# Causal multi-head attention gated by a top-two mixture of experts, plus residual

A Trainium2 kernel in raw Bass, and a series of changes to it. Each change is traced through the code, then its result is given.

The kernel normalises the input, projects it to queries, keys and values, and runs causal attention over four groups of four heads, with the exact row maximum of each query computed in a separate pass. The first three groups run in an `Fori` loop that interleaves the maxima of the next group. The expert layer runs between that loop and the last group's attention, and `Final` combines both results with the residual. PE fills `psS`, `psM` and `psO`, ACT exponentiates and evacuates, DVE takes maxima, Pool splits the maxima and scatters rows, and SP moves tiles through DRAM. Nothing is ordered across engines except by the counted semaphores in the code.

## The inputs

The reference program's inputs, by name, type and shape:

~~~text
L0_attn_x: float32 [1, 2048, 128]
L0_attn_w_qkv: float32 [3, 16, 8, 128]
L0_attn_w_o: float32 [128, 128]
L0_ffn_gate_w: float32 [8, 128]
L0_ffn_w1: float32 [8, 512, 128]
L0_ffn_w2: float32 [8, 128, 512]
L0_ffn_w3: float32 [8, 512, 128]
~~~

## The kernel

This version passes the check below. Parts that the changes do not touch are left out, as marked.

~~~python
from contextlib import ExitStack
import concourse.bass as bass
from concourse import mybir
F32 = mybir.dt.float32
BF16 = mybir.dt.bfloat16
U32 = mybir.dt.uint32
I32 = mybir.dt.int32
ALU = mybir.AluOpType
ACT = mybir.ActivationFunctionType
AX = mybir.AxisListType
P = 128
T = 2048
NT = T // P
D = 128
H = 16
DK = D // H
HG = 4
NG = H // HG
CW = 512
NC = T // CW
TC = CW // P
NPART = 3
SK = NPART * NPART * DK
SKM = SK + NPART
VW = 2 * DK
E = 8
F = 512
FC = F // P
MT = (2 * T + E * (P - 1)) // P
NEG = -3.0e38
EPS = 1e-5
JITTER2 = 2.0 * 0.01
SCALE = DK ** -0.5
UNITS = [(c, j) for c in range(NC) for j in range(TC * (c + 1))]
UNIT_AT = {u: q for q, u in enumerate(UNITS)}
NU = len(UNITS)
NPAIR = 2 * NU
def unit_columns(c, j):
    first = P * max(0, j - TC * c)
    return first, CW - first
# ... lines 41 to 51 left out
ITEMS = max_items()
NI = len(ITEMS)
TURN_AT = {it[1]: n for n, it in enumerate(ITEMS) if it[0] == "turn"}
LAST_BLOCK = {s: max(n for n, it in enumerate(ITEMS) if it[0] == "block" and it[1] // TC == s) for s in range(NC)}
def block_width(i, c):
    return CW if c < i // TC else P * (i % TC + 1)
def item_cost(it):
    return block_width(it[1], it[2]) + 60 if it[0] == "block" else 60
def max_share():
# ... lines 61 to 71 left out
SHARE = max_share()
def build(nc, x, wqkvT, woT, gateT, w1T, w3T, w2T, out):
    ctx = ExitStack()
    with ctx:
        def sb(name, shape, dt=F32):
            return ctx.enter_context(nc.sbuf_tensor(name, shape, dt))
        def sem(name):
            return ctx.enter_context(nc.semaphore(name))
        qparts = nc.dram_tensor("qparts", [NPART, DK, H, T], BF16, kind="Internal").ap()
        kparts = nc.dram_tensor("kparts", [NPART, DK, H, T], BF16, kind="Internal").ap()
        mparts = nc.dram_tensor("mparts", [NPART, H, T], BF16, kind="Internal").ap()
        vones = nc.dram_tensor("vones", [P, NT, H, VW], F32, kind="Internal").ap()
        attn_raw = nc.dram_tensor("attn_raw", [H, VW, T], F32, kind="Internal").ap()
        slot_x = nc.dram_tensor("slot_x", [MT * P, D], F32, kind="Internal").ap()
        slot_y = nc.dram_tensor("slot_y", [MT * P, D], F32, kind="Internal").ap()
        psS = ctx.enter_context(nc.psum_tensor("psS", [P, 4, CW], F32))
        psM = ctx.enter_context(nc.psum_tensor("psM", [P, 3, CW], F32))
        psO = ctx.enter_context(nc.psum_tensor("psO", [P, CW], F32))
        X = sb("X", [P, NT, D])
# ... lines 91 to 99 left out
        mv = sb("mv", [P, NT, 2])
        var_eps = sb("var_eps", [P, NT])
        minus_half = sb("minus_half", [P, TC])
        rstd = sb("rstd", [P, NT])
        ident = sb("ident", [P, P])
        identb = sb("identb", [P, P], BF16)
        behind = sb("behind", [P, P], BF16)
        before = sb("before", [P, P])
        ones = sb("ones", [P, P])
        causal = sb("causal", [P, CW])
        Vp = sb("Vp", [P, NT, H, VW])
        rest = sb("rest", [P, 2, CW])
        QA = sb("QA", [P, HG, T], BF16)
        KA = sb("KA", [P, HG, T], BF16)
        QB = sb("QB", [P, HG, T], BF16)
        KB = sb("KB", [P, HG, T], BF16)
        QP = QB[:, 0:NPART, :]
        KP = KB[:, 0:NPART, :]
        zeros = QA[:, :, :].rearrange("p h n -> p (h n)").bitcast(F32)[:, 0:MT * D // 3]
        VA = sb("VA", [P, NT, HG, VW])
# ... lines 120 to 154 left out
        va_in = [sem(f"va_in{p}") for p in range(NC)]
        m_mm = sem("m_mm")
        m_red = sem("m_red")
        m_full = sem("m_full")
        m_cut = sem("m_cut")
        m_chain = sem("m_chain")
        m_out = sem("m_out")
        d_passed, p_passed, l_passed = sem("d_passed"), sem("p_passed"), sem("l_passed")
        s_mm = sem("s_mm")
        s_exp = sem("s_exp")
        o_mm = sem("o_mm")
        o_row = sem("o_row")
        o_out = sem("o_out")
        route = Route(nc, sb, sem, zeros)
        ffn = Ffn(nc, sb, sem, probs[:, :, :, :].rearrange("p b h n -> p (b h) n"))
        fin = Final(nc, sem, QB, KB, Vp)
        def group(g):
            return bass.ds(g * HG, HG)
        block = ctx.enter_context(nc.Block())
        @block.sync
        def _(sp):
# ... lines 176 to 187 left out
            def load_m(g, p, done):
                sp.dma_start(QA[SK:SKM, :, p * CW:(p + 1) * CW],
                             mparts[:, group(g), p * CW:(p + 1) * CW]).then_inc(done, 16)
            def load_v(g, p):
                sp.dma_start(VA[:, p * TC:(p + 1) * TC, :, :].rearrange("p j h w -> p j (h w)"),
                             vones[:, p * TC:(p + 1) * TC, group(g), :].rearrange("p j h w -> p j (h w)")
                             ).then_inc(va_in[p], 16)
            def store_m(g, s):
                for a in range(NPART):
                    sp.dma_start(mparts[a, group(g), s * CW:(s + 1) * CW].rearrange("h (i n) -> h i n", n=P),
                                 mturn[a * HG * TC:(a + 1) * HG * TC, s, :]).then_inc(m_out, 16)
            orow4 = [orow[32 * h:32 * h + VW, :, :] for h in range(HG)]
            def store_o(g, c):
                for h in range(HG):
                    sp.dma_start(attn_raw[bass.ds(g * HG + h, 1), :, c * CW:(c + 1) * CW].rearrange("a w n -> (a w) n"),
                                 orow4[h][:, c, :]).then_inc(o_out, 16)
            sp.sem_inc(o_out, 1)
            for k in range(NC):
                sp.dma_start(X[:, TC * k:TC * (k + 1), :],
                             x[k * CW:(k + 1) * CW, :].rearrange("(i p) d -> p i d", p=P)).then_inc(x_in[k], 16)
            sp.wait_ge(route.zeroed, 1)
            for k in range(3):
                sp.dma_start(slot_x.rearrange("(p r) d -> p (r d)", p=P)[:, k * MT * D // 3:(k + 1) * MT * D // 3],
                             route.zeros[:, :]).then_inc(route.filled, 16)
            for k in range(NC):
                for w, (src, dst) in enumerate(((KP, kparts), (QP, qparts))):
# ... lines 214 to 223 left out
            sp.wait_ge(vones_out, 16)
            sp.wait_ge(route.filled, 48)
            sp.wait_ge(kset, 1)
            for p in range(NC):
# ... lines 228 to 230 left out
            for s in range(NC):
                sp.wait_ge(m_red, TURN_AT[s] + 1)
                store_m(0, s)
                sp.wait_ge(m_mm, LAST_BLOCK[s] + 1)
                load_q(QB, 1, s, qb_in[s])
                sp.wait_ge(m_out, 16 * NPART * (s + 1))
# ... lines 237 to 239 left out
            with sp.Fori(0, NG - 1) as g:
                nxt = (g + 2) % NG
                for c in range(NC):
                    if c == NC - 1:
                        for p in range(NC - 1):
                            q = UNIT_AT[(c, TC * p + TC - 1)]
                            sp.wait_ge(s_mm, NPAIR * g + 2 * q + 2)
                            load_k(KA, g + 1, p, ka_in[p])
                            sp.wait_ge(o_mm, NU * g + q + 1)
                            load_v(g + 1, p)
                    sp.wait_ge(m_red, NI * (g + 1) + TURN_AT[c] + 1)
                    store_m(g + 1, c)
                    sp.wait_ge(m_mm, NI * (g + 1) + LAST_BLOCK[c] + 1)
                    load_q(QB, nxt, c, qb_in[c])
                    if c == NC - 1:
                        for p in range(NC):
                            load_k(KB, nxt, p, kb_in[p])
                    q = UNIT_AT[(c, TC * c + TC - 1)]
                    sp.wait_ge(s_mm, NPAIR * g + 2 * q + 2)
                    if c == NC - 1:
                        load_k(KA, g + 1, c, ka_in[c])
                    load_q(QA, g + 1, c, qa_in[c])
                    sp.wait_ge(m_out, (16 * NPART * NC) * (g + 1) + 16 * NPART * (c + 1))
                    load_m(g + 1, c, qa_in[c])
                    sp.wait_ge(o_row, NC * g + c + 2)
                    store_o(g, c)
                    if c == NC - 1:
                        load_v(g + 1, c)
            ffn.sp(sp, slot_x, slot_y, route)
            for c in range(NC):
                sp.wait_ge(o_row, NC * (NG - 1) + c + 2)
                store_o(NG - 1, c)
            sp.wait_ge(o_out, 16 * H * NC + 1)
            fin.sp(sp, attn_raw, out)
        @block.gpsimd
        def _(pool):
            nc.gpsimd.memset(ident[:, :], 0.0).then_inc(cst, 1)
            nc.gpsimd.memset(ones[:, :], 1.0).then_inc(cst, 1)
            nc.gpsimd.memset(causal[:, :], 0.0).then_inc(cst, 1)
            nc.gpsimd.memset(minus_half[:, :], -0.5).then_inc(cst, 1)
            pool.wait_ge(cst, 4)
            nc.gpsimd.affine_select(out=ident[:, :], in_=ident[:, :], compare_op=ALU.not_equal, fill=1.0,
                                    base=0, pattern=[[-1, P]], channel_multiplier=1).then_inc(cst, 1)
            nc.gpsimd.affine_select(out=before[:, :], in_=ones[:, :], compare_op=ALU.is_gt, fill=0.0,
                                    base=0, pattern=[[1, P]], channel_multiplier=-1).then_inc(cst, 1)
            nc.gpsimd.affine_select(out=causal[:, CW - P:], in_=causal[:, CW - P:], compare_op=ALU.is_ge, fill=NEG,
                                    base=0, pattern=[[-1, P]], channel_multiplier=1).then_inc(cst, 1)
            pool.wait_ge(cst, 5)
            nc.gpsimd.tensor_copy(identb[:, :], ident[:, :]).then_inc(cst, 1)
            nc.gpsimd.memset(behind[:, :], 0.0).then_inc(cst, 1)
            pool.wait_ge(cst, 9)
            nc.gpsimd.affine_select(out=behind[:, :], in_=behind[:, :], compare_op=ALU.is_ge, fill=NEG,
                                    base=0, pattern=[[1, P]], channel_multiplier=-1).then_inc(cst, 1)
            for k in range(NC):
                pool.wait_ge(var_ok, k + 1)
                nc.gpsimd.tensor_tensor(rstd[:, TC * k:TC * k + TC], var_eps[:, TC * k:TC * k + TC],
                                        minus_half[:, 0:TC], ALU.pow).then_inc(rstd_ok, 1)
            route.pool_constants(pool)
            for n in range(2 * NC):
                dst = (KP, QP)[n % 2]
                pool.wait_ge(p2_ok, n + 1)
                cols = slice(n // 2 * CW, n // 2 * CW + CW)
                nc.gpsimd.tensor_tensor(dst[:, 2, cols], rest[:, n % 2, :], dst[:, 1, cols],
                                        ALU.subtract).then_inc(p3_ok, 1)
            pool.wait_ge(p3_ok, 2 * NC)
            nc.gpsimd.memset(KA[64:96, :, :], -1.0).then_inc(kset, 1)
            pool.wait_ge(kset, 1)
            def cut_maxima(gm, s):
                wait_apart(pool, m_full, gm * NC + s + 1, l_passed)
                nc.gpsimd.tensor_copy(msplit[:, s, 0, :], mfull[:, s, :]).then_inc(m_chain, 1)
                pool.wait_ge(m_chain, gm * (3 * NC) + 3 * s + 1)
                nc.gpsimd.tensor_tensor(mrest[:, s, :], mfull[:, s, :], msplit[:, s, 0, :],
                                        ALU.subtract).then_inc(m_chain, 1)
                wait_apart(pool, m_chain, gm * (3 * NC) + 3 * s + 2, l_passed)
                nc.gpsimd.tensor_copy(msplit[:, s, 1, :], mrest[:, s, :]).then_inc(m_chain, 1)
                pool.wait_ge(m_chain, gm * (3 * NC) + 3 * s + 3)
                nc.gpsimd.tensor_tensor(msplit[:, s, 2, :], mrest[:, s, :], msplit[:, s, 1, :],
                                        ALU.subtract).then_inc(m_cut, 1)
            route.pool_slots(pool)
            n = 0
            for s, upto in enumerate((4, 12, 22, 2 * NT)):
                while n < upto:
                    route.scatter(pool, xn, slot_x, n)
                    n += 1
                cut_maxima(0, s)
            with pool.Fori(0, NG - 1) as g:
                for s in range(NC):
                    cut_maxima(g + 1, s)
            ffn.pool(pool)
            for p in range(NC):
                pool.wait_ge(qb_in[p], 144 * (NG + 1))
                pool.wait_ge(kb_in[p], 48 * (NG + 1))
            for n in range(2 * NT):
                fin.gather(pool, route, slot_y, n)
        @block.scalar
        def _(act):
            act.sem_inc(o_row, 1)
            act.dma_start(wqkv_sb[:, :], wqkvT).then_inc(w_in, 16)
            act.dma_start(gate_sb[:, :], gateT).then_inc(w_in, 16)
            act.dma_start(wo_sb[:, :], woT).then_inc(w_in, 16)
            act.dma_start(W1[:, :].rearrange("p (e f) -> p e f", e=E), w1T.rearrange("e p f -> p e f")).then_inc(ew_in, 16)
            act.dma_start(W3[:, :].rearrange("p (e f) -> p e f", e=E), w3T.rearrange("e p f -> p e f")).then_inc(ew_in, 16)
            for e in range(E):
                act.dma_start(W2[:, e * FC * D:(e + 1) * FC * D].rearrange("p (c d) -> p c d", c=FC),
                              w2T[e].rearrange("(c p) d -> p c d", p=P)).then_inc(ew_in, 16)
            for k in range(NC):
                act.wait_ge(xt_ps, k + 1)
                nc.scalar.activation(xnT[:, k * CW:(k + 1) * CW], psS[:, k, :], ACT.Copy).then_inc(xt_ok, 1)
            act.wait_ge(v_set, 1)
            for n in range(2 * NC):
# ... lines 350 to 355 left out
                if n % 2:
                    k = n // 2
                    act.wait_ge(v_ps, k + 1)
                    nc.scalar.activation(Vp[:, k * TC:(k + 1) * TC, :, 0:DK],
                                         psS[:, k, :].rearrange("p (j h w) -> p j h w", j=TC, h=H),
                                         ACT.Copy).then_inc(v_ok, 1)
            route.act(act)
            def evacuate(g, c):
                act.wait_ge(o_mm, g * NU + UNIT_AT[(c, TC * c + TC - 1)] + 1)
                act.wait_ge(o_out, g * (16 * HG * NC) + 1)
                nc.scalar.activation(orow[:, c, :], psO[:, :], ACT.Copy).then_inc(o_row, 1)
            def exps(g):
                for q, (c, j) in enumerate(UNITS):
                    first, w = unit_columns(c, j)
                    for p in range(2):
                        act.wait_ge(s_mm, g * NPAIR + 2 * q + p + 1)
                        if p == 0 and q >= 2:
                            act.wait_ge(o_mm, g * NU + q - 1)
                        nc.scalar.activation(probs[:, q % 2, 2 * p:2 * p + 2, 0:w], psS[:, 2 * p:2 * p + 2, 0:w],
                                             ACT.Exp, scale=SCALE).then_inc(s_exp, 1)
                        if p == 0 and j == 0 and c > 0:
                            evacuate(g, c - 1)
                evacuate(g, NC - 1)
            with act.Fori(0, NG - 1) as g:
                exps(g)
            ffn.act(act, psS, psM)
# ... lines 382 to 384 left out
        def _(dve):
# ... lines 386 to 393 left out
            for k in range(NC):
# ... lines 395 to 404 left out
                for i in range(TC * k, TC * k + TC):
                    last = nc.vector.tensor_scalar(xn[:, i, :], X[:, i, :], mv[:, i, 0:1], rstd[:, i:i + 1],
                                                   ALU.subtract, ALU.mult)
                last.then_inc(xn_ok, 1)
            for n in range(2 * NC):
                dst = (KP, QP)[n % 2]
# ... lines 411 to 414 left out
                nc.vector.tensor_tensor(rest[:, n % 2, :], psM[:, n % 3, :], dst[:, 0, cols],
                                        ALU.subtract).then_inc(r1_ok, 1)
            dve.wait_ge(lg_ps, 1)
            route.dve(dve, link, psO)
            def max_item(gm, n):
                it = ITEMS[n]
                if ITEMS[n][0] == "block" and ITEMS[n][2] == ITEMS[n][1] // TC:
                    wait_apart(dve, m_mm, gm * NI + n + 1, d_passed)
                else:
                    dve.wait_ge(m_mm, gm * NI + n + 1)
                if it[0] == "turn":
                    dve.wait_ge(m_out, gm * (16 * NPART * NC))
                    nc.vector.tensor_copy(mturn[:, it[1], :], psM[:, n % 3, :].bitcast(BF16)[0:NPART * HG * TC, 0:P]
                                          ).then_inc(m_red, 1)
                    return
                _, i, c, h = it
                w = block_width(i, c)
                if c < i // TC:
                    nc.vector.tensor_reduce(out=mpart[:, h, i, c:c + 1], in_=psM[:, n % 3, :], axis=AX.X,
                                            op=ALU.max).then_inc(m_red, 1)
                else:
                    nc.vector.tensor_tensor_reduce(
                        out=junk[:, n % 3, 0:w], in0=psM[:, n % 3, 0:w], in1=causal[:, CW - w:], scale=1.0, scalar=NEG,
                        op0=ALU.add, op1=ALU.max, accum_out=mpart[:, h, i, c:c + 1]).then_inc(m_red, 1)
                if n in LAST_BLOCK.values():
                    s = i // TC
                    dve.wait_ge(m_red, gm * NI + n + 1)
                    nc.vector.tensor_reduce(out=mfull[:, s, :].rearrange("p (h i) -> p h i", h=HG),
                                            in_=mpart[:, :, s * TC:(s + 1) * TC, :], axis=AX.X,
                                            op=ALU.max).then_inc(m_full, 1)
            dve.wait_ge(cst, 7)
            for n in range(NI):
                max_item(0, n)
            with dve.Fori(0, NG - 1) as g:
                for n in range(NI):
                    max_item(g + 1, n)
            ffn.dve(dve, psS, psM, psO)
            fin.dve(dve, link, route, psS, X)
        @block.tensor
        def _(pe):
            pe.wait_ge(cst, 10)
            for k in range(NC):
                pe.wait_ge(xn_ok, k + 1)
                for i in range(TC):
                    last = nc.tensor.transpose(psS[:, k, i * P:(i + 1) * P], xn[:, k * TC + i, :], ident[:, :])
                last.then_inc(xt_ps, 1)
            pe.wait_ge(w_in, 48)
            for k in range(NC):
                pe.wait_ge(xt_ok, k + 1)
                for w in range(2):
# ... lines 465 to 467 left out
                    nc.tensor.matmul(psM[:, n % 3, :], wqkv_sb[:, (1 - w) * D:(2 - w) * D],
                                     xnT[:, k * CW:(k + 1) * CW], start=True, stop=True).then_inc(qk_ps, 1)
                for i in range(TC):
                    last = nc.tensor.matmul(psS[:, k, i * D:(i + 1) * D], xnT[:, k * CW + i * P:k * CW + (i + 1) * P],
                                            wqkv_sb[:, 2 * D:3 * D], start=True, stop=True)
                last.then_inc(v_ps, 1)
            for i in range(NT):
                last = nc.tensor.matmul(psO[:, i * E:(i + 1) * E], xnT[:, i * P:(i + 1) * P], gate_sb[:, :],
                                        start=True, stop=True)
            last.then_inc(lg_ps, 1)
            route.pe(pe, psO, before, ones)
            def max_item(gm, n):
                it = ITEMS[n]
                if n >= 3:
                    pe.wait_ge(m_red, gm * NI + n - 2)
                elif not (isinstance(gm, int) and gm == 0):
                    pe.wait_ge(m_red, gm * NI)
                if it[0] == "turn":
                    wait_apart(pe, m_cut, gm * NC + it[1] + 1, p_passed)
                    nc.tensor.transpose(psM[:, n % 3, :].bitcast(BF16)[0:NPART * HG * TC, 0:P],
                                        msplit[:, it[1], :, :].rearrange("p a m -> p (a m)"), identb[:, :]
                                        ).then_inc(m_mm, 1)
                    return
                _, i, c, h = it
                if i % TC == 0 and h == 0:
                    if c == 0:
                        pe.wait_ge(qb_in[i // TC], gm * (16 * 9) + 16 * 9)
                    if c == i // TC:
                        pe.wait_ge(kb_in[c], gm * 48 + 48)
                w = block_width(i, c)
                nc.tensor.matmul(psM[:, n % 3, 0:w], QB[0:SK, h, i * P:(i + 1) * P], KB[0:SK, h, c * CW:c * CW + w],
                                 start=True, stop=True).then_inc(m_mm, 1)
            def scores(g, q, p):
                c, j = UNITS[q]
                first, w = unit_columns(c, j)
                if q >= 1:
                    pe.wait_ge(s_exp, g * NPAIR + 2 * q + p - 1)
                if j == 0 and p == 0:
                    pe.wait_ge(qa_in[c], g * 160 + 160)
                if j == TC * c and p == 0:
                    pe.wait_ge(ka_in[c], g * 48 + 48)
                for u in range(2):
                    h = 2 * p + u
                    last = nc.tensor.matmul(psS[:, h, 0:w], KA[0:SKM, h, j * P:(j + 1) * P],
                                            QA[0:SKM, h, c * CW + first:(c + 1) * CW],
                                            start=True, stop=j < TC * c)
                    if j >= TC * c:
                        last = nc.tensor.matmul(psS[:, h, 0:P], identb[:, :], behind[:, :], start=False, stop=True)
                last.then_inc(s_mm, 1)
            def weigh(g, q):
                c, j = UNITS[q]
                first, w = unit_columns(c, j)
                pe.wait_ge(s_exp, g * NPAIR + 2 * q + 2)
                if j == TC * c:
                    pe.wait_ge(va_in[c], g * 16 + 16)
                if j == 0:
                    pe.wait_ge(o_row, g * NC + c + 1)
                for h in range(HG):
                    last = nc.tensor.matmul(psO[32 * h:32 * h + VW, first:CW], VA[:, j, h, :], probs[:, q % 2, h, 0:w],
                                            start=(j == 0), stop=(j == TC * c + TC - 1))
                last.then_inc(o_mm, 1)
            def attention(g, with_max):
                for q in range(NU):
                    n0, n1 = SHARE[q] if with_max else (0, 0)
                    mid = n0 + (n1 - n0) // 2
                    scores(g, q, 0)
                    for n in range(n0, mid):
                        max_item(g + 1, n)
                    if q:
                        weigh(g, q - 1)
                    scores(g, q, 1)
                    for n in range(mid, n1):
                        max_item(g + 1, n)
                weigh(g, NU - 1)
            pe.wait_ge(v_ok, NC)
            pe.wait_ge(o_zero, 1)
            for n in range(NI):
                max_item(0, n)
            with pe.Fori(0, NG - 1) as g:
                attention(g, True)
            pe.wait_ge(o_row, NC * (NG - 1) + 1)
            pe.wait_ge(m_red, NI * NG)
            pe.wait_ge(ew_in, 16 * (2 + E))
            ffn.pe(pe, ident, psS, psM, psO, W1, W3, W2, route)
            attention(NG - 1, False)
            fin.pe(pe, psS, wo_sb)
def wait_apart(eng, sem, value, passed):
    eng.wait_ge(sem, value)
    if not isinstance(value, int):
        eng.sem_inc(passed, 1)
class Route:
    def __init__(self, nc, sb, sem, zeros):
        self.nc = nc
        self.zeros = zeros
        t = lambda name, dt=F32: sb("rt_" + name, [P, NT, E], dt)
        self.L, self.L2, self.oh1, self.oh2, self.oh = t("L"), t("L2"), t("oh1"), t("oh2"), t("oh")
        self.key, self.absl, self.d1, self.d2 = t("key"), t("absl"), t("d1"), t("d2")
        self.fac, self.keep, self.e1, self.e2 = t("fac"), t("keep"), t("e1"), t("e2")
        self.desc = sb("rt_desc", [P, E])
        self.m1, self.m2, self.k1, self.k2 = (sb(f"rt_{n}", [P, NT]) for n in ("m1", "m2", "k1", "k2"))
        self.s1, self.s2, self.w1, self.w2 = (sb(f"rt_{n}", [P, NT]) for n in ("s1", "s2", "w1", "w2"))
        self.cum = [sb(f"rt_cum{b}", [P, 8 + NT, E]) for b in range(2)]
        self.pre = t("pre")
        self.tot = t("tot")
        self.slot = t("slot")
        self.over = sb("rt_over", [P, E, NT])
        self.steps = sb("rt_steps", [P, NT])
        self.tiles = [sb(f"rt_tiles{b}", [P, 4 + E]) for b in range(2)]
        self.ntile = sb("rt_ntile", [P, E])
        self.base = sb("rt_base", [P, E])
        self.sf = [sb(f"rt_sf{b}", [P, NT]) for b in range(2)]
        self.si = [sb(f"rt_si{b}", [P, NT], I32) for b in range(2)]
        self.tau = sb("rt_tau", [P, MT])
        self.tcmp = sb("rt_tcmp", [P, MT, E - 1])
        self.texp = sb("rt_texp", [P, MT])
        self.tile_expert = sb("rt_tile_expert", [P, MT], I32)
        self.zeroed = sem("rt_zeroed")
        self.filled = sem("rt_filled")
        self.cst = sem("rt_cst")
        self.d_ok = sem("rt_d_ok")
        self.e_ok = sem("rt_e_ok")
        self.oh_ok = sem("rt_oh_ok")
        self.pre_ps = sem("rt_pre_ps")
        self.slots_ok = sem("rt_slots_ok")
        self.scattered = sem("rt_scattered")
    def pool_constants(self, pool):
        nc = self.nc
        nc.gpsimd.memset(self.zeros[:, :], 0.0).then_inc(self.zeroed, 1)
        nc.gpsimd.iota(self.desc[:, :], [[-1, E]], base=E, channel_multiplier=0,
                       allow_small_or_imprecise_dtypes=True).then_inc(self.cst, 1)
        nc.gpsimd.iota(self.steps[:, :], [[P, NT]], base=0, channel_multiplier=0,
                       allow_small_or_imprecise_dtypes=True).then_inc(self.cst, 1)
        nc.gpsimd.iota(self.tau[:, :], [[1, MT]], base=0, channel_multiplier=0,
                       allow_small_or_imprecise_dtypes=True).then_inc(self.cst, 1)
    def act(self, act):
        act.wait_ge(self.d_ok, 1)
        self.nc.scalar.activation(self.e1[:, :, :], self.d1[:, :, :], ACT.Exp, scale=-1.0).then_inc(self.e_ok, 1)
        act.wait_ge(self.d_ok, 2)
        self.nc.scalar.activation(self.e2[:, :, :], self.d2[:, :, :], ACT.Exp, scale=-1.0).then_inc(self.e_ok, 1)
    def pe(self, pe, psO, before, ones):
        nc = self.nc
        pe.wait_ge(self.oh_ok, 1)
        ohf = self.oh[:, :, :].rearrange("p i e -> p (i e)")
        nc.tensor.matmul(psO[:, 128:256], before[:, :], ohf, start=True, stop=True)
        nc.tensor.matmul(psO[:, 256:384], ones[:, :], ohf, start=True, stop=True).then_inc(self.pre_ps, 1)
    def dve(self, dve, link, psO):
        nc = self.nc
        v = nc.vector
        A = lambda t: t[:, :, :]
        over_e = lambda t: t[:, :].unsqueeze(2).to_broadcast([P, NT, E])
        desc = self.desc[:, :].unsqueeze(1).to_broadcast([P, NT, E])
        dve.wait_ge(self.cst, 3)
        for t in (*self.cum, *self.tiles):
            last = v.memset(t[...] if False else (t[:, :, :] if len(t.shape) == 3 else t[:, :]), 0.0)
# ... lines 622 to 637 left out
        link(v.tensor_tensor(A(self.key), over_e(self.m2), A(self.L), ALU.subtract))
        v.tensor_scalar(A(self.d2), A(self.key), 0.0, None, ALU.max).then_inc(self.d_ok, 1)
        link(v.tensor_tensor(A(self.fac), A(self.absl), over_e(self.m1), ALU.max))
        link(v.scalar_tensor_tensor(out=A(self.keep), in0=A(self.fac), scalar=JITTER2, in1=A(self.d1),
# ... lines 642 to 686 left out
        v.tensor_copy(self.tile_expert[:, :], self.texp[:, :]).then_inc(self.slots_ok, 1)
    def pool_slots(self, pool):
        pool.wait_ge(self.slots_ok, 3)
        pool.wait_ge(self.filled, 48)
    def scatter(self, pool, xn, slot_x, n):
        i, b = n // 2, n % 2
        pool.indirect_dma_start(
            out=slot_x, out_offset=bass.IndirectOffsetOnAxis(ap=self.si[b][:, i:i + 1].bitcast(U32), axis=0),
            in_=xn[:, i, :], in_offset=None).then_inc(self.scattered, 16)
class Ffn:
    STEPS = MT + 3
    FIRST, BODY = 6, 6
    AHEAD = 2
    def __init__(self, nc, sb, sem, probs):
        self.nc = nc
        self.xg = sb("ff_xg", [P, 3, D])
        self.xT = sb("ff_xT", [P, 2, P])
        self.sg = probs[:, 0:2, :]
        self.hh = probs[:, 2:4, :]
        self.hT = probs[:, 4:6, :]
        self.y = sb("ff_y", [P, 3, D])
        self.x_in = [sem(f"ff_x_in{u}") for u in range(3)]
        self.y_out = [sem(f"ff_y_out{u}") for u in range(3)]
        self.t_mm = sem("ff_t_mm")
        self.t_ok = sem("ff_t_ok")
        self.u1_mm = sem("ff_u1_mm")
        self.u3_mm = sem("ff_u3_mm")
        self.g_ok = sem("ff_g_ok")
        self.h_ok = sem("ff_h_ok")
        self.ht_mm = sem("ff_ht_mm")
        self.ht_ok = sem("ff_ht_ok")
        self.y_mm = sem("ff_y_mm")
        self.y_ok = sem("ff_y_ok")
    def steps(self, eng, step):
        for s in range(self.FIRST):
            step(s, s, s // 3)
# ... lines 723 to 730 left out
    def live(s, lag):
        return not isinstance(s, int) or 0 <= s - lag < MT
    @staticmethod
    def wait(eng, sem, value):
        if not isinstance(value, int) or value > 0:
            eng.wait_ge(sem, value)
    def sp(self, sp, slot_x, slot_y, route):
        sp.wait_ge(route.scattered, 16 * 2 * NT)
        def load(s, v, k):
            if isinstance(s, int):
                if s >= MT:
                    return
                if s >= 3:
                    sp.wait_ge(self.t_mm, s - 2)
                src = slot_x[s * P:(s + 1) * P, :]
            else:
                sp.wait_ge(self.t_mm, s - 2)
                src = slot_x[bass.ds(s * P, P), :]
            sp.dma_start(self.xg[:, v % 3, :], src).then_inc(self.x_in[v % 3], 16)
        def step(s, v, k):
            load(s + self.AHEAD, v + self.AHEAD, k)
            if self.live(s, 3):
                sp.wait_ge(self.y_ok, s - 2)
                dst = slot_y[(s - 3) * P:(s - 2) * P, :] if isinstance(s, int) else slot_y[bass.ds((s - 3) * P, P), :]
                sp.dma_start(dst, self.y[:, v % 3, :]).then_inc(self.y_out[v % 3], 16)
        for s in range(self.AHEAD):
            load(s, s, 0)
        self.steps(sp, step)
    def pe(self, pe, ident, psS, psM, psO, W1, W3, W2, route):
        nc = self.nc
        def weights(tau):
            at = route.tile_expert[0:1, tau:tau + 1] if isinstance(tau, int) else route.tile_expert[0:1, bass.ds(tau, 1)]
            return pe.value_load(at, min_val=0, max_val=E - 1)
        def step(s, v, k):
            if self.live(s, 0):
                pe.wait_ge(self.x_in[v % 3], k * 16 + 16)
                self.wait(pe, self.t_ok, s)
                nc.tensor.transpose(psM[:, 2, 0:P], self.xg[:, v % 3, :], ident[:, :]).then_inc(self.t_mm, 1)
            if self.live(s, 1):
                b = (v - 1) % 2
                e = weights(s - 1)
                pe.wait_ge(self.t_ok, s)
                self.wait(pe, self.h_ok, s - 2)
                nc.tensor.matmul(psS[:, 2 * b, :], self.xT[:, b, :], W1[:, bass.ds(e * F, F)],
                                 start=True, stop=True).then_inc(self.u1_mm, 1)
                nc.tensor.matmul(psS[:, 2 * b + 1, :], self.xT[:, b, :], W3[:, bass.ds(e * F, F)],
                                 start=True, stop=True).then_inc(self.u3_mm, 1)
            if self.live(s, 2):
                b = (v - 2) % 2
                pe.wait_ge(self.h_ok, s - 1)
                self.wait(pe, self.ht_ok, s - 3)
                for c in range(FC):
                    last = nc.tensor.transpose(psM[:, b, c * P:(c + 1) * P], self.hh[:, b, c * P:(c + 1) * P],
                                               ident[:, :])
                last.then_inc(self.ht_mm, 1)
            if self.live(s, 3):
                b = (v - 3) % 2
                e = weights(s - 3)
                pe.wait_ge(self.ht_ok, s - 2)
                self.wait(pe, self.y_ok, s - 3)
                for c in range(FC):
                    last = nc.tensor.matmul(psO[:, 0:D], self.hT[:, b, c * P:(c + 1) * P],
                                            W2[:, bass.ds(e * (FC * D) + c * D, D)], start=(c == 0), stop=(c == FC - 1))
                last.then_inc(self.y_mm, 1)
        pe.wait_ge(route.slots_ok, 3)
        self.steps(pe, step)
        pe.wait_ge(self.h_ok, MT)
        pe.wait_ge(self.y_ok, MT)
    def dve(self, dve, psS, psM, psO):
        nc = self.nc
        def step(s, v, k):
            if self.live(s, 0):
                dve.wait_ge(self.t_mm, s + 1)
                self.wait(dve, self.u3_mm, s - 1)
                nc.vector.tensor_copy(self.xT[:, v % 2, :], psM[:, 2, 0:P]).then_inc(self.t_ok, 1)
            if self.live(s, 1):
                b = (v - 1) % 2
                dve.wait_ge(self.g_ok, s)
                dve.wait_ge(self.u3_mm, s)
                self.wait(dve, self.ht_mm, s - 2)
                nc.vector.tensor_tensor(self.hh[:, b, :], self.sg[:, b, :], psS[:, 2 * b + 1, :],
                                        ALU.mult).then_inc(self.h_ok, 1)
            if self.live(s, 3):
                dve.wait_ge(self.y_mm, s - 2)
                if isinstance(s, int):
                    self.wait(dve, self.y_out[v % 3], 16 * (k - 1))
                else:
                    dve.wait_ge(self.y_out[v % 3], k * 16 - 16)
                nc.vector.tensor_copy(self.y[:, v % 3, :], psO[:, 0:D]).then_inc(self.y_ok, 1)
        self.steps(dve, step)
    def act(self, act, psS, psM):
        nc = self.nc
        def step(s, v, k):
            if self.live(s, 1):
                b = (v - 1) % 2
                act.wait_ge(self.u1_mm, s)
                self.wait(act, self.h_ok, s - 2)
                nc.scalar.activation(self.sg[:, b, :], psS[:, 2 * b, :], ACT.Silu).then_inc(self.g_ok, 1)
            if self.live(s, 2):
                b = (v - 2) % 2
                act.wait_ge(self.ht_mm, s - 1)
                self.wait(act, self.y_mm, s - 3)
                nc.scalar.activation(self.hT[:, b, :], psM[:, b, :], ACT.Copy).then_inc(self.ht_ok, 1)
        self.steps(act, step)
    def pool(self, pool):
        for u in range(3):
            pool.wait_ge(self.y_out[u], 16 * (MT // 3))
class Final:
    def __init__(self, nc, sem, QB, KB, Vp):
        self.nc = nc
        halves = []
        for stack in (QB, KB):
            flat = stack[:, :, :].rearrange("p h n -> p (h n)").bitcast(F32)
            halves += [flat[:, b * T:(b + 1) * T] for b in range(2)]
        tiled = [half.rearrange("p (i d) -> p i d", d=D) for half in halves]
        self.rows = tiled[0:2]
        self.gate = tiled[2]
        self.res = tiled[3]
        flat = Vp[:, :, :, :].rearrange("p i h w -> p (i h w)")
        self.num, self.den = (flat[:, b * T:(b + 1) * T] for b in range(2))
        self.rows_in = sem("fn_rows_in")
        self.mix_ok = sem("fn_mix_ok")
        self.gate_ok = sem("fn_gate_ok")
        self.nd_in = [sem(f"fn_nd_in{c}") for c in range(NC)]
        self.attn_ok = sem("fn_attn_ok")
        self.proj_mm = sem("fn_proj_mm")
        self.res_ok = sem("fn_res_ok")
        self.out_ok = sem("fn_out_ok")
        self.c = sem("fn_chain")
    def gather(self, pool, route, slot_y, n):
        i, b = n // 2, n % 2
        pool.indirect_dma_start(
            out=self.rows[b][:, i, :], out_offset=None, in_=slot_y,
            in_offset=bass.IndirectOffsetOnAxis(ap=route.si[b][:, i:i + 1].bitcast(U32), axis=0),
        ).then_inc(self.rows_in, 16)
    def sp(self, sp, attn_raw, out):
        for c in range(NC):
            for dst, r in ((self.num, 0), (self.den, DK)):
                sp.dma_start(dst[:, c * CW:(c + 1) * CW],
                             attn_raw[:, r:r + DK, c * CW:(c + 1) * CW]).then_inc(self.nd_in[c], 16)
        for c in range(NC):
            sp.wait_ge(self.res_ok, c + 1)
            sp.dma_start(out[c * CW:(c + 1) * CW, :].rearrange("(i p) d -> p i d", p=P),
                         self.res[:, c * TC:(c + 1) * TC, :]).then_inc(self.out_ok, 16)
        sp.wait_ge(self.out_ok, 16 * NC)
    def act(self, act):
        for c in range(NC):
            act.wait_ge(self.mix_ok, c + 1)
            view = self.gate[:, c * TC:(c + 1) * TC, :]
            self.nc.scalar.activation(view, view, ACT.Silu).then_inc(self.gate_ok, 1)
    def dve(self, dve, link, route, psS, X):
        nc = self.nc
        dve.wait_ge(self.rows_in, 16 * 2 * NT)
        for c in range(NC):
            for i in range(c * TC, (c + 1) * TC):
                last = nc.vector.tensor_scalar(self.rows[0][:, i, :], self.rows[0][:, i, :], route.w1[:, i:i + 1], None,
                                               ALU.mult)
            link(last)
            for i in range(c * TC, (c + 1) * TC):
                last = nc.vector.scalar_tensor_tensor(out=self.gate[:, i, :], in0=self.rows[1][:, i, :],
                                                      scalar=route.w2[:, i:i + 1], in1=self.rows[0][:, i, :],
                                                      op0=ALU.mult, op1=ALU.add)
            last.then_inc(self.mix_ok, 1)
        for c in range(NC):
            cols = slice(c * CW, (c + 1) * CW)
            dve.wait_ge(self.nd_in[c], 32)
            link(nc.vector.reciprocal(self.den[:, cols], self.den[:, cols]))
            nc.vector.tensor_tensor(self.num[:, cols], self.num[:, cols], self.den[:, cols],
                                    ALU.mult).then_inc(self.attn_ok, 1)
        for c in range(NC):
            tiles = slice(c * TC, (c + 1) * TC)
            dve.wait_ge(self.proj_mm, c + 1)
            dve.wait_ge(self.gate_ok, c + 1)
            link(nc.vector.tensor_tensor(self.res[:, tiles, :], self.gate[:, tiles, :],
                                         psS[:, c, :].rearrange("p (i d) -> p i d", d=D), ALU.mult))
            nc.vector.tensor_tensor(self.res[:, tiles, :], self.res[:, tiles, :], X[:, tiles, :],
                                    ALU.add).then_inc(self.res_ok, 1)
    def pe(self, pe, psS, wo_sb):
        for c in range(NC):
            pe.wait_ge(self.attn_ok, c + 1)
            for i in range(TC):
                last = self.nc.tensor.matmul(psS[:, c, i * D:(i + 1) * D],
                                             self.num[:, c * CW + i * P:c * CW + (i + 1) * P], wo_sb[:, :],
                                             start=True, stop=True)
            last.then_inc(self.proj_mm, 1)
def kernel(L0_attn_x, L0_attn_w_qkv, L0_attn_w_o, L0_ffn_gate_w, L0_ffn_w1, L0_ffn_w2, L0_ffn_w3):
    import numpy as np
# ... lines 918 to 932 left out
    args = {n: nc.dram_tensor(n, a.shape, F32, kind="ExternalInput").ap() for n, a in arrays.items()}
    args["out"] = nc.dram_tensor("out", (T, D), F32, kind="ExternalOutput").ap()
# ... lines 935 to 938 left out
~~~

## The check

Each version is built for the chip and then run in the instruction-level simulator with its race detector on. The run must end, and the outputs must be finite and agree with the reference within bounds. A version can fail by a data race (a PSUM bank conflict among them), a semaphore race, a deadlock, NaN or inf, wrong values, a read of memory that it has not written, or a refusal by the build. The simulator fills memory that was never written with NaN and refuses most reads of bytes that still belong to an earlier tile.

## Change 1, to the kernel above

This one passes the check and is taken as given; a later change starts from it.

~~~diff
--- before.py
+++ after.py
@@ -201,7 +201,6 @@
                 for h in range(HG):
                     sp.dma_start(attn_raw[bass.ds(g * HG + h, 1), :, c * CW:(c + 1) * CW].rearrange("a w n -> (a w) n"),
                                  orow4[h][:, c, :]).then_inc(o_out, 16)
-            sp.sem_inc(o_out, 1)
             for k in range(NC):
                 sp.dma_start(X[:, TC * k:TC * (k + 1), :],
                              x[k * CW:(k + 1) * CW, :].rearrange("(i p) d -> p i d", p=P)).then_inc(x_in[k], 16)
@@ -261,15 +260,15 @@
                     load_q(QA, g + 1, c, qa_in[c])
                     sp.wait_ge(m_out, (16 * NPART * NC) * (g + 1) + 16 * NPART * (c + 1))
                     load_m(g + 1, c, qa_in[c])
-                    sp.wait_ge(o_row, NC * g + c + 2)
+                    sp.wait_ge(o_row, NC * g + c + 1)
                     store_o(g, c)
                     if c == NC - 1:
                         load_v(g + 1, c)
             ffn.sp(sp, slot_x, slot_y, route)
             for c in range(NC):
-                sp.wait_ge(o_row, NC * (NG - 1) + c + 2)
+                sp.wait_ge(o_row, NC * (NG - 1) + c + 1)
                 store_o(NG - 1, c)
-            sp.wait_ge(o_out, 16 * H * NC + 1)
+            sp.wait_ge(o_out, 16 * HG * H)
             fin.sp(sp, attn_raw, out)
         @block.gpsimd
         def _(pool):
@@ -333,7 +332,6 @@
                 fin.gather(pool, route, slot_y, n)
         @block.scalar
         def _(act):
-            act.sem_inc(o_row, 1)
             act.dma_start(wqkv_sb[:, :], wqkvT).then_inc(w_in, 16)
             act.dma_start(gate_sb[:, :], gateT).then_inc(w_in, 16)
             act.dma_start(wo_sb[:, :], woT).then_inc(w_in, 16)
@@ -362,15 +360,15 @@
             route.act(act)
             def evacuate(g, c):
                 act.wait_ge(o_mm, g * NU + UNIT_AT[(c, TC * c + TC - 1)] + 1)
-                act.wait_ge(o_out, g * (16 * HG * NC) + 1)
+                act.wait_ge(o_out, g * (16 * HG * NC))
                 nc.scalar.activation(orow[:, c, :], psO[:, :], ACT.Copy).then_inc(o_row, 1)
             def exps(g):
                 for q, (c, j) in enumerate(UNITS):
                     first, w = unit_columns(c, j)
                     for p in range(2):
                         act.wait_ge(s_mm, g * NPAIR + 2 * q + p + 1)
-                        if p == 0 and q >= 2:
-                            act.wait_ge(o_mm, g * NU + q - 1)
+                        if p == 0:
+                            act.wait_ge(o_mm, g * NU + max(0, q - 1))
                         nc.scalar.activation(probs[:, q % 2, 2 * p:2 * p + 2, 0:w], psS[:, 2 * p:2 * p + 2, 0:w],
                                              ACT.Exp, scale=SCALE).then_inc(s_exp, 1)
                         if p == 0 and j == 0 and c > 0:
@@ -483,7 +481,7 @@
                 elif not (isinstance(gm, int) and gm == 0):
                     pe.wait_ge(m_red, gm * NI)
                 if it[0] == "turn":
-                    wait_apart(pe, m_cut, gm * NC + it[1] + 1, p_passed)
+                    pe.wait_ge(m_cut, gm * NC + it[1] + 1)
                     nc.tensor.transpose(psM[:, n % 3, :].bitcast(BF16)[0:NPART * HG * TC, 0:P],
                                         msplit[:, it[1], :, :].rearrange("p a m -> p (a m)"), identb[:, :]
                                         ).then_inc(m_mm, 1)
@@ -521,7 +519,7 @@
                 if j == TC * c:
                     pe.wait_ge(va_in[c], g * 16 + 16)
                 if j == 0:
-                    pe.wait_ge(o_row, g * NC + c + 1)
+                    pe.wait_ge(o_row, g * NC + c)
                 for h in range(HG):
                     last = nc.tensor.matmul(psO[32 * h:32 * h + VW, first:CW], VA[:, j, h, :], probs[:, q % 2, h, 0:w],
                                             start=(j == 0), stop=(j == TC * c + TC - 1))
@@ -545,7 +543,7 @@
                 max_item(0, n)
             with pe.Fori(0, NG - 1) as g:
                 attention(g, True)
-            pe.wait_ge(o_row, NC * (NG - 1) + 1)
+            pe.wait_ge(o_row, NC * (NG - 1))
             pe.wait_ge(m_red, NI * NG)
             pe.wait_ge(ew_in, 16 * (2 + E))
             ffn.pe(pe, ident, psS, psM, psO, W1, W3, W2, route)
@@ -695,7 +693,7 @@
             in_=xn[:, i, :], in_offset=None).then_inc(self.scattered, 16)
 class Ffn:
     STEPS = MT + 3
-    FIRST, BODY = 6, 6
+    FIRST, BODY = 3, 6
     AHEAD = 2
     def __init__(self, nc, sb, sem, probs):
         self.nc = nc
~~~

## Change 2, on top of change 1

This one passes the check and is taken as given; a later change starts from it.

~~~diff
--- before.py
+++ after.py
@@ -159,9 +159,9 @@
         m_cut = sem("m_cut")
         m_chain = sem("m_chain")
         m_out = sem("m_out")
-        d_passed, p_passed, l_passed = sem("d_passed"), sem("p_passed"), sem("l_passed")
         s_mm = sem("s_mm")
         s_exp = sem("s_exp")
+        s_sel = sem("s_sel")
         o_mm = sem("o_mm")
         o_row = sem("o_row")
         o_out = sem("o_out")
@@ -304,12 +304,12 @@
             nc.gpsimd.memset(KA[64:96, :, :], -1.0).then_inc(kset, 1)
             pool.wait_ge(kset, 1)
             def cut_maxima(gm, s):
-                wait_apart(pool, m_full, gm * NC + s + 1, l_passed)
+                pool.wait_ge(m_full, gm * NC + s + 1)
                 nc.gpsimd.tensor_copy(msplit[:, s, 0, :], mfull[:, s, :]).then_inc(m_chain, 1)
                 pool.wait_ge(m_chain, gm * (3 * NC) + 3 * s + 1)
                 nc.gpsimd.tensor_tensor(mrest[:, s, :], mfull[:, s, :], msplit[:, s, 0, :],
                                         ALU.subtract).then_inc(m_chain, 1)
-                wait_apart(pool, m_chain, gm * (3 * NC) + 3 * s + 2, l_passed)
+                pool.wait_ge(m_chain, gm * (3 * NC) + 3 * s + 2)
                 nc.gpsimd.tensor_copy(msplit[:, s, 1, :], mrest[:, s, :]).then_inc(m_chain, 1)
                 pool.wait_ge(m_chain, gm * (3 * NC) + 3 * s + 3)
                 nc.gpsimd.tensor_tensor(msplit[:, s, 2, :], mrest[:, s, :], msplit[:, s, 1, :],
@@ -416,10 +416,7 @@
             route.dve(dve, link, psO)
             def max_item(gm, n):
                 it = ITEMS[n]
-                if ITEMS[n][0] == "block" and ITEMS[n][2] == ITEMS[n][1] // TC:
-                    wait_apart(dve, m_mm, gm * NI + n + 1, d_passed)
-                else:
-                    dve.wait_ge(m_mm, gm * NI + n + 1)
+                dve.wait_ge(m_mm, gm * NI + n + 1)
                 if it[0] == "turn":
                     dve.wait_ge(m_out, gm * (16 * NPART * NC))
                     nc.vector.tensor_copy(mturn[:, it[1], :], psM[:, n % 3, :].bitcast(BF16)[0:NPART * HG * TC, 0:P]
@@ -549,10 +546,6 @@
             ffn.pe(pe, ident, psS, psM, psO, W1, W3, W2, route)
             attention(NG - 1, False)
             fin.pe(pe, psS, wo_sb)
-def wait_apart(eng, sem, value, passed):
-    eng.wait_ge(sem, value)
-    if not isinstance(value, int):
-        eng.sem_inc(passed, 1)
 class Route:
     def __init__(self, nc, sb, sem, zeros):
         self.nc = nc
~~~

## Change 3, to the kernel above

~~~diff
--- before.py
+++ after.py
@@ -362,15 +362,15 @@
             route.act(act)
             def evacuate(g, c):
                 act.wait_ge(o_mm, g * NU + UNIT_AT[(c, TC * c + TC - 1)] + 1)
-                act.wait_ge(o_out, g * (16 * HG * NC) + 1)
+                act.wait_ge(o_out, g * (16 * HG * NC))
                 nc.scalar.activation(orow[:, c, :], psO[:, :], ACT.Copy).then_inc(o_row, 1)
             def exps(g):
                 for q, (c, j) in enumerate(UNITS):
                     first, w = unit_columns(c, j)
                     for p in range(2):
                         act.wait_ge(s_mm, g * NPAIR + 2 * q + p + 1)
-                        if p == 0 and q >= 2:
-                            act.wait_ge(o_mm, g * NU + q - 1)
+                        if p == 0:
+                            act.wait_ge(o_mm, g * NU + max(0, q - 1))
                         nc.scalar.activation(probs[:, q % 2, 2 * p:2 * p + 2, 0:w], psS[:, 2 * p:2 * p + 2, 0:w],
                                              ACT.Exp, scale=SCALE).then_inc(s_exp, 1)
                         if p == 0 and j == 0 and c > 0:
@@ -521,7 +521,7 @@
                 if j == TC * c:
                     pe.wait_ge(va_in[c], g * 16 + 16)
                 if j == 0:
-                    pe.wait_ge(o_row, g * NC + c + 1)
+                    pe.wait_ge(o_row, g * NC + c)
                 for h in range(HG):
                     last = nc.tensor.matmul(psO[32 * h:32 * h + VW, first:CW], VA[:, j, h, :], probs[:, q % 2, h, 0:w],
                                             start=(j == 0), stop=(j == TC * c + TC - 1))
@@ -545,7 +545,7 @@
                 max_item(0, n)
             with pe.Fori(0, NG - 1) as g:
                 attention(g, True)
-            pe.wait_ge(o_row, NC * (NG - 1) + 1)
+            pe.wait_ge(o_row, NC * (NG - 1))
             pe.wait_ge(m_red, NI * NG)
             pe.wait_ge(ew_in, 16 * (2 + E))
             ffn.pe(pe, ident, psS, psM, psO, W1, W3, W2, route)
~~~

The change lowers by one the `o_out` wait in `evacuate` and the tensor engine's `o_row` waits, keeps both initial increments, and adds `o_mm` waits for the first two units. Two things are to be checked: whether `weigh` starts a new column in `psO` only after `evacuate` has read the previous one, and whether `evacuate` rewrites `orow` only after the previous group's stores complete.

`act.sem_inc(o_row, 1)` stays, so `o_row` stands at g * 4 + c + 1 once c columns of group g are evacuated, and `weigh`'s wait for `g * NC + c` is met one evacuation early. `weigh` also waits for `s_exp` at `g * NPAIR + 2 * q + 2`, the second exp of the column's first unit. ACT, a strict FIFO, runs `evacuate(g, c - 1)` before that exp, and for c = 0 the previous group's last evacuation. `psO` has been read in time.

`orow` is read by 4 * 4 = 16 stores per group, 16 increments each, 256 in all. With `sp.sem_inc(o_out, 1)` the count after group 0 is 257, while `evacuate` in group 1 waits for 256. The four stores of `store_o(0, 3)` go out with no wait between them and carry the count from 193 to 257. The Trainium skill's page "DMA: Bandwidth & Descriptors" says only the full count means that all data landed. At 256 one engine's share is outstanding. The wait can be met before all of those stores have landed, and it therefore races.

Verdict: it fails with a semaphore race.

Result: the version failed with a semaphore race.

~~~text
SemaphoreRace: Activation (I-1420) waits for semaphore $159 o_out >= 256, which can be met part-way through SP (I-699) (incremented it to 209), SP (I-704) (incremented it to 225), SP (I-709) (incremented it to 241), SP (I-714) (incremented it to 257): on hardware the wait may pass before all of it has landed.
~~~

## Change 4, to the kernel above

~~~diff
--- before.py
+++ after.py
@@ -267,9 +267,9 @@
                         load_v(g + 1, c)
             ffn.sp(sp, slot_x, slot_y, route)
             for c in range(NC):
-                sp.wait_ge(o_row, NC * (NG - 1) + c + 2)
+                sp.wait_ge(o_row, NC * (NG - 1) + c + 1)
                 store_o(NG - 1, c)
-            sp.wait_ge(o_out, 16 * H * NC + 1)
+            sp.wait_ge(o_out, 16 * HG * H)
             fin.sp(sp, attn_raw, out)
         @block.gpsimd
         def _(pool):
~~~

The change lowers by one the sync engine's `o_row` waits before the last group's stores and its final `o_out` wait, leaving the initial increments of both semaphores in place. Two things are to be checked: whether each `store_o(NG - 1, c)` starts only after `evacuate(NG - 1, c)` has written `orow`, and whether `fin.sp` reads `attn_raw` only after every store has landed.

`o_row` begins at 1 through `act.sem_inc(o_row, 1)`, and three groups of four evacuations bring it to 13. The lowered wait before `store_o(NG - 1, 0)` is 4 * 3 + 0 + 1 = 13, already met before the last group's attention begins; `evacuate(3, 0)` is what raises it to 14. After `ffn.sp`, SP therefore issues the four stores of `orow[:, 0, :]` with nothing tying them to that evacuation. The evacuation itself waits for `o_out` at 3 * 256 + 1 = 769, which the initial 1 and the 48 stores of the first three groups supply. None of the new stores is inside that count. ACT writes `orow[:, 0, :]` while SP's DMAs read it, a data race, and they can carry the third group's values.

The final wait asks for 16 * 4 * 16 = 1024, while 64 stores and the initial increment make 1025. One engine's part of a store can be missing when `fin.sp` loads `attn_raw`, a second fault. It is met later, because `store_o(3, 3)` first needs `o_row` at 16, which takes `evacuate(3, 2)`.

Verdict: it fails with a data race.

Result: the version failed with a data race.

~~~text
RaceCondition: Single-core race (core 0)
WRITE(xnT) without proper synchronization with prior op READ(xnT) that updates o_out to 785, but this WRITE only waited on o_out >= 769. The prior op is SDMA packets on HWDGE queue of SP (qSPDynamicHW) engines 0,1,2,3,4,5,6,7,8,9,10,11,12,13,14,15 (#670 on engine 0).
Prior Instruction I-878 :  SP DMACopy wait:S[o_row]>=13 out=[dt.float32@attn_raw_set+393216:[[2048, 16], [1, 512]]] in=[dt.float32@xnT_set:[[2048, 16], [1, 512]]] queue=qSPDynamicHW mode=Copy oob_is_err=True cce_op=AluOpType.bypass single_packet=False ant_dge_precooked=True  update:S[o_out]+=16
Current Instruction I-1957 : ACT Activation wait:S[o_out]>=769 out=[dt.float32@xnT_set:[[2048, 128], [1, 512]]] in=[dt.float32@psO_set:[[512, 128], [1, 512]], 0, 1, 0] func=ActivationFunctionType.Copy  update:S[o_row]++1
~~~

## Change 5, on top of change 2

~~~diff
--- before.py
+++ after.py
@@ -161,7 +161,6 @@
         m_out = sem("m_out")
         s_mm = sem("s_mm")
         s_exp = sem("s_exp")
-        s_sel = sem("s_sel")
         o_mm = sem("o_mm")
         o_row = sem("o_row")
         o_out = sem("o_out")
@@ -447,7 +446,7 @@
             fin.dve(dve, link, route, psS, X)
         @block.tensor
         def _(pe):
-            pe.wait_ge(cst, 10)
+            pe.wait_ge(cst, 8)
             for k in range(NC):
                 pe.wait_ge(xn_ok, k + 1)
                 for i in range(TC):
~~~

The change deletes the unused semaphore `s_sel` and lowers the tensor engine's opening wait on `cst` from 10 to 8, while Pool still builds `behind` with two further increments. Two things are to be checked: whether some other wait orders the finished `behind` before the matmul in `scores` reads it, and whether `cst` at 8 guarantees that `ident`, `identb`, `before` and `ones` are complete.

`behind` is written by Pool's memset and `affine_select` that give the ninth and tenth increments of `cst`, and PE reads it in `scores`, in the matmul of `identb` and `behind`. No PE wait on `cst` covers them now. Before `attention`, PE runs every `max_item(0, n)`, whose turns wait for `m_cut` up to 0 * 4 + 3 + 1 = 4. Pool raises `m_cut` in `cut_maxima`, later in its program than the `affine_select` on `behind`. The Trainium skill's page "GPSIMD Engine Reference" says that each Q7 core starts an instruction once it has finished its share of the one before, and that an instruction completes when all eight cores are done. `m_cut` at 4 therefore implies a finished `behind`.

On `cst`, the memsets of `ident`, `ones`, `causal` and `minus_half` give 1 to 4. The three selects on `ident`, `before` and `causal` give 5 to 7, and the copy into `identb` gives 8. By the same order the eighth increment implies the seven before it, so all four operands are complete at 8. `s_sel` has no line besides its declaration.

Verdict: it passes the check.

Result: the version passed the check.
